# A change to a kernel

A Trainium2 kernel in raw Bass. Each change is traced through the code before it is run; then its result is given, and at the end why.

## The inputs

From the reference program:

~~~python
kernel_name = 'mk_conv_attn_hybrid_d2_conv_nchw512_r4_a742fb'
~~~

The reference program's inputs, by name, type and shape:

~~~text
x: float32 [4, 128, 16, 16]
L0_conv_gn_g: float32 [128]
L0_conv_gn_b: float32 [128]
L0_conv_pin_w: float32 [128, 128]
L0_conv_pin_b: float32 [128]
L0_conv_ln1_g: float32 [128]
L0_conv_ln1_b: float32 [128]
L0_conv_vproj_w: float32 [128, 128]
L0_conv_vproj_b: float32 [128]
L0_conv_mvp_w: float32 [128, 128]
L0_conv_mvp_b: float32 [128]
L0_conv_soff_w: float32 [128, 128]
L0_conv_soff_b: float32 [128]
L0_conv_attw_w: float32 [128, 64]
L0_conv_attw_b: float32 [64]
L0_conv_mop_w: float32 [128, 128]
L0_conv_mop_b: float32 [128]
L0_conv_dout_w: float32 [128, 128]
L0_conv_dout_b: float32 [128]
L0_conv_ln3_g: float32 [128]
L0_conv_ln3_b: float32 [128]
L0_conv_geglu_w: float32 [128, 1024]
L0_conv_geglu_b: float32 [1024]
L0_conv_dense_w: float32 [512, 128]
L0_conv_dense_b: float32 [128]
L0_conv_pout_w: float32 [128, 128]
L0_conv_pout_b: float32 [128]
L1_attn_wq: float32 [128, 128]
L1_attn_wk: float32 [128, 128]
L1_attn_wv: float32 [128, 128]
L1_attn_wproj: float32 [128, 128]
L1_ffn_gate_weight: float32 [16, 128]
L1_ffn_w1: float32 [16, 512, 128]
L1_ffn_w2: float32 [16, 128, 512]
~~~

## The kernel

This version passes the check below. Parts that the changes do not touch are left out, as marked.

~~~python
from contextlib import ExitStack
import concourse.bass as bass
from concourse import mybir
ALU = mybir.AluOpType
ACT = mybir.ActivationFunctionType
AX_X = mybir.AxisListType.X
F32 = mybir.dt.float32
BF16 = mybir.dt.bfloat16
F32R = mybir.dt.float32r
U32 = mybir.dt.uint32
I32 = mybir.dt.int32
P = 128
B, C, HW = 4, 128, 256
T = B * HW
TILES = T // P
HALF = T // 2
NH, DH, NP = 8, 16, 8
HP = NH * NP
GROUPS = 8
# ... lines 20 to 26 stand in the diff
EPS = 1e-5
ROUND = 1.5 * 2 ** 23
def columns(**widths):
    at, where = 0, {}
    for name, n in widths.items():
        where[name] = (at, at + n)
# ... lines 33 to 43 stand in the diff
        def sem(name):
            return ctx.enter_context(nc.semaphore(name))
        ps = ctx.enter_context(nc.psum_tensor("ps", [P, 8, 512], F32))
        ones_mean = sb("ones_mean", [P, P])
        ident = sb("ident", [P, P])
# ... lines 49 to 55 left out
        own_i = sb("own_i", [P, E, E], I32)
        own_f = sb("own_f", [P, E, E])
        eps_c = sb("eps_c", [P, 1])
# ... lines 59 to 70 stand in the diff
        arena = sb("arena", [P, E * FT * P])
        w2_sb = arena[:, :].rearrange("f (n d) -> f n d", d=P)
        def W(name):
            a, b = WAT[name]
            return w_sb[:, a:b]
# ... lines 76 to 81 left out
        def tok(name):
            return sb(name, [P, TILES, C])
        x_sb = sb("x_sb", [P, T])
# ... lines 85 to 87 left out
        q_c = sb("q_c", [P, T])
# ... lines 89 to 92 left out
        gelu_g = sb("gelu_g", [P, 2, HALF])
        ff = sb("ff", [P, GE, T])
        x1_k = tok("x1_k")
        z1 = q_c
# ... lines 97 to 120 left out
        proj = sb("proj", [P, TILES, 3 * HP])
# ... lines 122 to 132 left out
        wk3 = sb("wk3", [P, TILES, HP, NK])
        terms_t = sb("terms_t", [P, 2, T], BF16)
        val = sb("val", [P, B, NH, NK, DH])
        n_val = B * NH * NK * DH
        hot_words = 2 * NP * HALF // 2
        hot = arena[:, 0:hot_words].bitcast(BF16).rearrange("r (u p b q) -> r u p b q", u=2, p=NP, b=B)
        val_p = [arena[:, hot_words + i * n_val // 2:hot_words + (i + 1) * n_val // 2].bitcast(BF16).rearrange(
            "r (b h k d) -> r b h k d", b=B, h=NH, k=NK) for i in range(PARTS)]
        at_r = hot_words + PARTS * n_val // 2
        val_r = arena[:, at_r:at_r + n_val].rearrange("r (b h k d) -> r b h k d", b=B, h=NH, k=NK)
# ... lines 143 to 158 stand in the diff
        top = sb("top", [P, TILES, 8])
        top_i = sb("top_i", [P, TILES, 8], U32)
        top_f = sb("top_f", [P, TILES, TOPK])
# ... lines 162 to 167 left out
        gap = sb("gap", [P, TILES])
# ... lines 169 to 172 left out
        route = sb("route", [P, TILES, E])
        route_t = val[0:E, :, :, :, :].rearrange("e b h k d -> e (b h k d)")[:, 0:T]
        cnt = sb("cnt", [P, E])
# ... lines 176 to 183 stand in the diff
        h_col = sb("h_col", [P, 2, FT, E])
        y_mean = sb("y_mean", [E, P])
# ... lines 186 to 192 stand in the diff
        gn_moments, gn_grouped, gn_varied, gn_stded, xn_ready = sems(
            "gn_moments gn_grouped gn_varied gn_stded xn_ready")
        pin_mm, t0_ready, fuse_mm, fuse_ready = sems("pin_mm t0_ready fuse_mm fuse_ready")
        lns = {n: {k: sem(f"{n}_{k}") for k in ("var", "std", "rstd", "norm", "turned", "out")}
               for n in ("ln1", "ln3", "lna", "lnf")}
        proj_mm, proj_ready, val_mm, val_ready, val_p0, val_r1, val_p1 = sems(
            "proj_mm proj_ready val_mm val_ready val_p0 val_r1 val_p1")
        logit_sub, logit_exp, x_abs, hat_x_ready, rest_ready, y_abs, hat_y_ready = sems(
            "logit_sub logit_exp x_abs hat_x_ready rest_ready y_abs hat_y_ready")
        terms_ready, terms_mm, terms_t_ready, wk3_ready = sems("terms_ready terms_mm terms_t_ready wk3_ready")
        dist_mm, hot_ready, g_ready, g_free, prod_free = sems("dist_mm hot_ready g_ready g_free prod_free")
        msda_mm, msda_c_ready, out_mm, t1_ready, t1_mm, t1_c_ready = sems(
# ... lines 205 to 214 stand in the diff
            "lg_mm gap_ready e2_ready route_ready rt_mm route_t_ready cnt_mm")
        z2_parted, w1h_ready, w1_parted, mb_mm, xm_ready, h_mm, h_used = sems(
            "z2_parted w1h_ready w1_parted mb_mm xm_ready h_mm h_used")
        hmean_ready, hcol_ready, y_mm, y_ready, moe_mm, y_out_ready = sems(
            "hmean_ready hcol_ready y_mm y_ready moe_mm y_out_ready")
        def half(t, h):
            return t[:, h * HALF:(h + 1) * HALF]
        def four(t, h):
            return t[:, 4 * h:4 * h + 4, :].rearrange("k t c -> k (t c)")
        def rows4(t):
# ... lines 225 to 231 stand in the diff
            a = WAT["attw"][1]
            for b in range(B):
                sp.dma_start(x_sb[:, b * HW:(b + 1) * HW], x[b]).then_inc(ld_x[b], 16)
            sp.dma_start(v_sb[:, :], vectors).then_inc(ld_v, 16)
# ... lines 236 to 244 stand in the diff
            sp.dma_start(w2_sb, w2_t).then_inc(ld_w2, 16)
            with sp.Fori(0, E // 2 - 1) as i:
                for n in range(2):
                    sp.wait_ge(w1_parted, 2 * i + n + 1)
                    sp.dma_start(w1_sb[:, n, :], w1_t[bass.ds(2 * i + 2 + n, 1)].rearrange("e d f -> (e d) f")).then_inc(
                        ld_w1[n], 16)
            for h in range(2):
                sp.wait_ge(y_out_ready, h + 1)
                sp.dma_start(out[2 * h:2 * h + 2].rearrange("b c l -> c b l"),
                             half(y_out, h).rearrange("c (b l) -> c b l", b=2)).then_inc(stored, 16)
# ... lines 255 to 271 stand in the diff
                                    base=0, pattern=[[-1, P]], channel_multiplier=1).then_inc(consts, 1)
            nc.gpsimd.iota(row_i[:, :], pattern=[[0, 1]], base=0, channel_multiplier=1).then_inc(consts, 1)
            nc.gpsimd.iota(expert_i[:, :], pattern=[[1, E]], base=0, channel_multiplier=0).then_inc(consts, 1)
# ... lines 275 to 277 left out
            s3 = sel[:, :, :, :].rearrange("k h p j -> k (h p) j")
            nc.gpsimd.iota(s3, pattern=[[0, 4 * NP], [-2, P]], base=0, channel_multiplier=0,
                           allow_small_or_imprecise_dtypes=True).then_inc(sel_ready, 1)
            for k, (op, fill) in enumerate([(ALU.is_equal, 0.0), (ALU.not_equal, 1.0), (ALU.not_equal, 1.0)]):
# ... lines 282 to 301 stand in the diff
                nc.gpsimd.tensor_copy(half(z2_h, h).bitcast(F32R), half(z2, h)).then_inc(z2_parted, 1)
            for h in range(2):
                pool.wait_ge(z2_parted, h + 1)
                nc.gpsimd.tensor_tensor(half(z2_l, h), half(z2, h), half(z2_h, h), ALU.subtract).then_inc(z2_parted, 1)
            with pool.Fori(0, E // 2) as i:
                for n in range(2):
                    pool.wait_ge(ld_w1[n], 16 * i + 16)
                    pool.wait_ge(h_mm, 2 * FT * i + FT * n + FT)
                    nc.gpsimd.tensor_tensor(w1_h[:, n, :], w1_sb[:, n, :],
                                            one_c[:, 0:1].to_broadcast([P, F]), ALU.mult).then_inc(w1h_ready, 1)
# ... lines 312 to 316 left out
        def _(act):
            def ln_std_of(s):
                for h in range(2):
                    act.wait_ge(s["var"], h + 1)
                    nc.scalar.activation(ln_std[:, 4 * h:4 * h + 4], ln_mv[:, 4 * h:4 * h + 4, 1], ACT.Sqrt,
                                         bias=eps_c[:, 0:1]).then_inc(s["std"], 1)
            def ln_out(s, bank, dst, gain=1.0, bias=0.0):
                for h in range(2):
                    act.wait_ge(s["turned"], 4 * (h + 1))
                    nc.scalar.activation(half(dst, h), ps[:, bank + h, :], ACT.Identity,
                                         scale=gain, bias=bias).then_inc(s["out"], 1)
# ... lines 328 to 343 left out
            for k in range(NK):
                nc.scalar.activation(hat_y[:, k, :, :], y_rest[:, :, :], ACT.Abs,
                                     bias=shift_c[:, k:k + 1]).then_inc(y_abs, 1)
            for k in range(NK):
                act.wait_ge(y_abs, k + 1)
                nc.scalar.activation(hat_y[:, k, :, :], hat_y[:, k, :, :], ACT.Relu,
                                     scale=-1.0, bias=1.0).then_inc(hat_y_ready, 1)
# ... lines 351 to 354 left out
            def one_hots(i, u):
                act.wait_ge(g_ready, 4 * i + 2 * u + 1)
                for c in range(NP // 2):
                    act.wait_ge(dist_mm, 8 * i + 4 * u + c + 1)
                    nc.scalar.activation(hot[:, u, 2 * c:2 * c + 2, :, :],
                                         ps[:, 2 * (c % 2):2 * (c % 2) + 2, :].rearrange("r p (b q) -> r p b q", b=B),
                                         ACT.Relu, scale=-1.0, bias=one_less_sq[:, 0:1]).then_inc(hot_ready, 1)
# ... lines 362 to 364 left out
            for h in range(2):
                act.wait_ge(msda_mm, 4 * (h + 1))
                nc.scalar.activation(half(msda_c, h), ps[:, h, :], ACT.Copy).then_inc(msda_c_ready, 1)
            ln_std_of(lns["ln3"])
            ln_out(lns["ln3"], 4, hn, V("ln3_g"), V("ln3_b"))
            n = 0
            for j in range(GE):
                for h in range(2):
# ... lines 373 to 375 left out
                    nc.scalar.activation(gelu_g[:, n % 2, :], ps[:, n % 2, :], ACT.Gelu,
                                         bias=V("geglu_b", GE + j)).then_inc(gelu_ready, 1)
                    n += 1
            for h in range(2):
                act.wait_ge(t1_mm, 4 * (h + 1))
# ... lines 381 to 398 stand in the diff
            ln_std_of(lns["lnf"])
            ln_out(lns["lnf"], 2, z2)
            for h in range(2):
                act.wait_ge(x2_mm, 4 * (h + 1))
                nc.scalar.activation(half(x2_c, h), ps[:, 6 + h, :], ACT.Copy).then_inc(x2_c_ready, 1)
            act.wait_ge(gap_ready, 1)
            nc.scalar.activation(e2[:, :], gap[:, :], ACT.Exp).then_inc(e2_ready, 1)
            with act.Fori(0, E // 2) as i:
                for n in range(2):
                    for f in range(FT):
                        act.wait_ge(h_mm, 2 * FT * i + FT * n + f + 1 + H_CREDIT)
# ... lines 410 to 413 left out
                        act.wait_ge(h_used, 2 * FT * i + FT * n + f + 1 + FREE_CREDIT)
        @block.vector
        def _(dve):
            count = [0]
            def link(ins):
                count[0] += 1
                ins.then_inc(dve_step, 1)
                dve.wait_ge(dve_step, count[0])
            def ln_stats(s, src, h):
                for t in range(4 * h, 4 * h + 4):
                    ins = nc.vector.bn_stats(ln_st[:, t, :], src[:, t, :])
                link(ins)
                for t in range(4 * h, 4 * h + 4):
                    ins = nc.vector.bn_aggr(ln_mv[:, t, :], ln_st[:, t, :])
# ... lines 428 to 442 left out
            for b in range(B):
                dve.wait_ge(ld_x[b], 16)
                ins = nc.vector.bn_stats(gn_st[:, b, :], x_sb[:, b * HW:(b + 1) * HW])
            link(ins)
            for b in range(B):
                ins = nc.vector.bn_aggr(gn_mv[:, b, :], gn_st[:, b, :])
# ... lines 449 to 461 left out
            for b in range(B):
                cols = slice(b * HW, (b + 1) * HW)
                nc.vector.tensor_scalar(xn[:, cols], x_sb[:, cols], gn_scale[:, b:b + 1], gn_shift[:, b:b + 1],
                                        ALU.mult, ALU.add).then_inc(xn_ready, 1)
            for n, name in enumerate(("vproj_b", "mop_b", "dense_b")):
                nc.vector.tensor_scalar(bias_c[:, n, :], ones_mean[:, :], float(P), V(name),
                                        ALU.mult, ALU.mult).then_inc(dve_consts, 1)
            dve.wait_ge(ld_r, 16)
            for h in range(2):
                dve.wait_ge(pin_mm, 4 * (h + 1))
                nc.vector.tensor_tensor(t0_k[:, 4 * h:4 * h + 4, :], psum4(h), rows4(R("pin_b")), ALU.add).then_inc(t0_ready, 1)
                dve.wait_ge(t0_ready, h + 1)
                ln_stats(lns["ln1"], t0_k, h)
            dve.wait_ge(consts, CONSTS)
            nc.vector.tensor_copy(ident_b[:, :], ident[:, :])
            nc.vector.tensor_copy(expert_f[:, :], expert_i[:, :])
            nc.vector.tensor_scalar(own_f[:, :, :], own_i[:, :, :], 0.0, None, ALU.is_equal)
            link(nc.vector.tensor_copy(row_f[:, :], row_i[:, :]))
# ... lines 480 to 485 stand in the diff
            nc.vector.tensor_tensor(b_val[:, :], ps[:, 4, 256:384], R("mvp_b"), ALU.add).then_inc(fuse_ready, 1)
            nc.vector.tensor_tensor(b_out[:, :], ps[:, 4, 384:512], R("dout_b"), ALU.add).then_inc(fuse_ready, 1)
            nc.vector.tensor_copy(w_dp[:, :, :], psum4(5)).then_inc(fuse_ready, 1)
            nc.vector.tensor_tensor(b_dp[:, :], ps[:, 6, 0:128], R("pout_b"), ALU.add).then_inc(fuse_ready, 1)
            for t in range(TILES):
                dve.wait_ge(proj_mm, 2 * (t // 2) + 2)
                nc.vector.tensor_tensor(proj[:, t, :], ps[:, 4 + t // 2, 256 * (t % 2):256 * (t % 2) + 3 * HP],
                                        r_sb[:, RAT["soff_b"][0]:RAT["attw_b"][1]], ALU.add).then_inc(proj_ready, 1)
            dve.wait_ge(proj_ready, TILES)
            link(nc.vector.tensor_scalar(y_half[:, :, :], proj[:, :, HP:2 * HP], 0.5, (HW - 3) / 4, ALU.mult, ALU.add))
            link(nc.vector.tensor_scalar(y_half[:, :, :], y_half[:, :, :], 0.0, float(HW // 2 - 1), ALU.max, ALU.min))
            link(nc.vector.tensor_scalar(pair[:, :, :], y_half[:, :, :], ROUND, -ROUND, ALU.add, ALU.add))
# ... lines 498 to 558 left out
            for h in range(2):
                nc.vector.tensor_tensor(t0_k[:, 4 * h:4 * h + 4, :], t0_k[:, 4 * h:4 * h + 4, :], rows4(b_out[:, :]),
                                        ALU.add).then_inc(t0_ready, 1)
            for h in range(2):
                dve.wait_ge(out_mm, 4 * (h + 1))
                dve.wait_ge(t0_ready, 3 + h)
                nc.vector.tensor_tensor(t1_k[:, 4 * h:4 * h + 4, :], psum4(2 + h), t0_k[:, 4 * h:4 * h + 4, :],
                                        ALU.add).then_inc(t1_ready, 1)
# ... lines 567 to 570 left out
            for j in range(GE):
                for h in range(2):
                    dve.wait_ge(gelu_ready, n + 1)
                    dve.wait_ge(lin_mm, n + 1)
                    nc.vector.scalar_tensor_tensor(out=half(ff[:, j, :], h), in0=ps[:, 2 + n % 2, :],
                                                   scalar=V("geglu_b", j), in1=gelu_g[:, n % 2, :],
                                                   op0=ALU.add, op1=ALU.mult).then_inc(ff_ready, 1)
                    n += 1
            for h in range(2):
                dve.wait_ge(x1_mm, 4 * (h + 1))
                nc.vector.tensor_tensor(x1_k[:, 4 * h:4 * h + 4, :], psum4(4 + h), rows4(b_dp[:, :]), ALU.add).then_inc(x1_ready, 1)
# ... lines 582 to 621 stand in the diff
                                        ALU.add).then_inc(x2_ready, 1)
                dve.wait_ge(x2_ready, h + 1)
                ln_stats(lns["lnf"], x2_k, h)
            ln_apply(lns["lnf"], x2_k)
            dve.wait_ge(lg_mm, 1)
            link(nc.vector.tensor_copy(lg[:, :, :], ps[:, 4, 0:TILES * E].rearrange("t (n e) -> t n e", e=E)))
            for t in range(TILES):
                ins = nc.vector.max(top[:, t, :], lg[:, t, :])
            link(ins)
            nc.vector.tensor_tensor(gap[:, :], top[:, :, 1], top[:, :, 0], ALU.subtract).then_inc(gap_ready, 1)
            for t in range(TILES):
                ins = nc.vector.max_index(top_i[:, t, :], top[:, t, :], lg[:, t, :])
            link(ins)
            link(nc.vector.tensor_copy(top_f[:, :, :], top_i[:, :, 0:TOPK]))
            ex = expert_f[:, :].unsqueeze(1).to_broadcast([P, TILES, E])
# ... lines 637 to 643 stand in the diff
            nc.vector.memset(lmax[:, 0:1], 0.0).then_inc(h_mm, H_CREDIT)
            nc.vector.memset(lmax[:, 1:2], 0.0).then_inc(h_used, FREE_CREDIT)
            nc.vector.memset(lmax[:, 2:3], 0.0).then_inc(y_mm, Y_CREDIT)
            def masked(e, n):
                dve.wait_ge(h_mm, FT * e + FT)
                for h in range(2):
                    dve.wait_ge(mb_mm, 2 * e + h + 1)
                    nc.vector.tensor_tensor(half(xm_h[:, n, :], h), half(z2_h, h), ps[:, h, :], ALU.mult)
                    nc.vector.tensor_tensor(half(xm_l[:, n, :], h), half(z2_l, h), ps[:, h, :],
                                            ALU.mult).then_inc(xm_ready, 1)
            def means(e, n):
                dve.wait_ge(h_used, FT * e + FT + FREE_CREDIT)
                dve.wait_ge(y_mm, e + 1)
                nc.vector.tensor_scalar(h_mean[:, n, :], h_sum[:, bass.ds(e, 1), :].rearrange("p e f -> p (e f)"),
                                        inv_cnt[:, bass.ds(e, 1)], None, ALU.mult).then_inc(hmean_ready, 1)
                dve.wait_ge(hmean_ready, e + 1)
                nc.vector.tensor_tensor(h_col[:, n, :, :], h_mean[:, n, :].unsqueeze(2).to_broadcast([P, FT, E]),
                                        own_f[:, bass.ds(e, 1), :].to_broadcast([P, FT, E]),
                                        ALU.mult).then_inc(hcol_ready, 1)
# ... lines 663 to 696 left out
        def _(pe):
# ... lines 698 to 702 left out
            def tile_of(bank, t):
                return ps[:, bank + t // 4, P * (t % 4):P * (t % 4) + P]
# ... lines 705 to 714 left out
                nc.tensor.matmul(ps[:, 5, j * P:(j + 1) * P], W("denseT")[:, j * P:(j + 1) * P], W("pout"))
# ... lines 716 to 721 left out
            nc.tensor.matmul(ps[:, 6, 0:128], bias_c[:, 2, :], W("pout")).then_inc(fuse_mm, 1)
# ... lines 723 to 747 left out
            def distances(i, u, c):
                pe.wait_ge(hot_ready, 8 * i + 4 * u + c + 1)
                for p in (2 * c, 2 * c + 1):
                    ins = nc.tensor.matmul(ps[:, 2 * (c % 2) + p % 2, :],
# ... lines 752 to 755 left out
            def gather(i, u, b):
# ... lines 757 to 760 left out
                for p in range(NP):
                    for s in range(PARTS):
                        rhs = val_p[s][:, b, bass.ds(i, 1), :, :].rearrange("r h k d -> r (h k d)")
                        ins = nc.tensor.matmul(ps[:, 4 + b, p * NK * DH:(p + 1) * NK * DH], hot[:, u, p, b, :], rhs,
# ... lines 765 to 795 left out
            for t in range(TILES):
                pe.wait_ge(t1_ready, t // 4 + 1)
                nc.tensor.transpose(tile_of(6, t), t1_k[:, t, :], ident[:, :]).then_inc(t1_mm, 1)
            turn(lns["ln3"], 4)
            n = 0
            geglu = W("geglu")
            for j in range(GE):
                for h in range(2):
                    pe.wait_ge(lns["ln3"]["out"], h + 1)
                    if n >= 2:
                        pe.wait_ge(gelu_ready, n - 1)
                    nc.tensor.matmul(ps[:, n % 2, :], geglu[:, (GE + j) * P:(GE + j + 1) * P], half(hn, h)).then_inc(gate_mm, 1)
                    if n >= 2:
                        pe.wait_ge(ff_ready, n - 1)
                    nc.tensor.matmul(ps[:, 2 + n % 2, :], geglu[:, j * P:(j + 1) * P], half(hn, h)).then_inc(lin_mm, 1)
                    n += 1
            for t in range(TILES):
                cols = slice(t * P, (t + 1) * P)
                nc.tensor.matmul(tile_of(4, t), x_sb[:, cols], ident[:, :], start=True, stop=False)
                pe.wait_ge(t1_c_ready, t // 4 + 1)
                nc.tensor.matmul(tile_of(4, t), t1_c[:, cols], W("pout"), start=False, stop=False)
                for j in range(GE):
                    pe.wait_ge(ff_ready, 2 * j + t // 4 + 1)
# ... lines 819 to 875 stand in the diff
            attend(B - 2, 0, False)
            attend(B - 1, 1, True)
            pe.wait_ge(o_ready, B + 1)
            for t in range(TILES):
                nc.tensor.transpose(tile_of(4, t), o_tok[:, t, :, :].rearrange("q h d -> q (h d)"),
                                    ident[:, :]).then_inc(ot_mm, 1)
            for t in range(TILES):
                pe.wait_ge(o_c_ready, t // 4 + 1)
                nc.tensor.matmul(tile_of(0, t), o_c[:, t * P:(t + 1) * P], W("wproj")).then_inc(ap_mm, 1)
            turn(lns["lnf"], 2)
            for t in range(TILES):
                pe.wait_ge(x2_ready, t // 4 + 1)
                nc.tensor.transpose(tile_of(6, t), x2_k[:, t, :], ident[:, :]).then_inc(x2_mm, 1)
            for t in range(TILES):
                pe.wait_ge(lns["lnf"]["out"], t // 4 + 1)
# ... lines 891 to 897 stand in the diff
            pe.wait_ge(x2_c_ready, 2)
            for t in range(TILES):
                ins = nc.tensor.matmul(ps[:, 7, 0:E], ones_mean[:, :], chosen[:, t, :], start=(t == 0), stop=(t == TILES - 1))
            ins.then_inc(cnt_mm, 1)
            nc.tensor.matmul(ps[0:E, 6, 0:P], zero_c[:, :], ident[:, :], start=True, stop=False, skip_group_check=True)
            def choose(e):
                for h in range(2):
                    if not (isinstance(e, int) and e == 0):
                        pe.wait_ge(xm_ready, 2 * e + h - 1)
                    nc.tensor.matmul(ps[:, h, :], ident_b[:, bass.ds(e, 1)].to_broadcast([P, P]),
                                     half(chosen_t, h)).then_inc(mb_mm, 1)
            def hidden(e, n):
                pe.wait_ge(w1_parted, e + 1)
                pe.wait_ge(xm_ready, 2 * e + 2)
                for f in range(FT):
                    pe.wait_ge(h_used, FT * e + f + 1)
                    c = 2 + 2 * (f % 2)
                    cols = slice(f * P, (f + 1) * P)
                    for h in range(2):
# ... lines 917 to 919 left out
                        ins = nc.tensor.matmul(o, w1_l[:, n, cols], half(xm_h[:, n, :], h), start=False, stop=True)
                    ins.then_inc(h_mm, 1)
            def mean_out(e, n):
                pe.wait_ge(hcol_ready, e + 1)
                for f in range(FT):
                    ins = nc.tensor.matmul(ps[0:E, 6, 0:P], h_col[:, n, f, :],
# ... lines 926 to 947 left out
            for t in range(TILES):
                nc.tensor.transpose(ps[0:E, t // 4, P * (t % 4):P * (t % 4) + P], route[:, t, :],
                                    ident[:, :]).then_inc(rt_mm, 1)
# ... lines 951 to 954 left out
            pe.wait_ge(h_used, E * FT + FREE_CREDIT)
            for h in range(2):
                nc.tensor.matmul(ps[:, 2 + h, :], y_mean[:, :], half(route_t, h)).then_inc(moe_mm, 1)
def kernel(**inputs):
    import numpy as np
    import concourse.bacc as bacc
    from concourse.bass_utils import run_bass_kernel_spmd as run
# ... lines 962 to 973 stand in the diff
    arrays = dict(
        x=a["x"].reshape(B, C, HW),
# ... lines 976 to 983 stand in the diff
    nc = bacc.Bacc("TRN2", target_bir_lowering=False, num_devices=1)
    feeds, args = {}, []
    for name, v in arrays.items():
        v = np.ascontiguousarray(v)
        feeds[f"in_{name}"] = v
        args.append(nc.dram_tensor(f"in_{name}", v.shape, F32, kind="ExternalInput").ap())
    out = nc.dram_tensor("out", (B, C, HW), F32, kind="ExternalOutput").ap()
    build(nc, *args, out)
    r = run(nc, [feeds], core_ids=[0])
    return r.results[0]["out"].reshape(B, C, 16, 16)
~~~

## The check

Each version is built for the chip and then run in the instruction-level simulator with its race detector on. The run must end, and the outputs must be finite and agree with the reference within bounds. A version can fail by a data race, a semaphore race, a deadlock, NaN or inf, wrong values, a read of memory that it has not written, or a refusal by the build. The simulator fills memory that was never written with NaN and refuses most reads of bytes that still belong to an earlier tile.

## Change 1, to the kernel above

~~~diff
--- before.py
+++ after.py
@@ -20,7 +20,9 @@
 NK = 3
 PARTS = 3
 AH, AD = 8, 16
-AD1 = AD + 1
+HROWS = 64
+SPLIT = 3 * AD
+PAIRS = AH // 2
 E, TOPK, F = 16, 2, 512
 FT = F // P
 GE = 4
@@ -33,11 +35,11 @@
         at += n
     return where, at
 WAT, WTOTAL = columns(pin=C, vprojT=C, mvp=C, soff=2 * HP, attw=HP, mopT=C, dout=C,
-                      geglu=2 * GE * P, denseT=GE * P, pout=C, wv=C, wproj=C, gate=E)
+                      geglu=2 * GE * P, denseT=GE * P, pout=C, wq=AH * HROWS, wk=AH * HROWS, wv=C, wproj=C, gate=E)
 VAT, VTOTAL = columns(gn_g=1, gn_b=1, ln1_g=1, ln1_b=1, vproj_b=1, mop_b=1,
                       ln3_g=1, ln3_b=1, geglu_b=2 * GE, dense_b=1)
 RAT, RTOTAL = columns(mvp_b=C, soff_b=2 * HP, attw_b=HP, pin_b=C, dout_b=C, pout_b=C)
-def build(nc, x, weights, vectors, rows, wq_t, wk_t, w1_t, w2_t, out):
+def build(nc, x, weights, vectors, rows, w1_t, w2_t, out):
     with ExitStack() as ctx:
         def sb(name, shape, dt=F32):
             return ctx.enter_context(nc.sbuf_tensor(name, shape, dt))
@@ -59,12 +61,15 @@
         one_c = sb("one_c", [P, 1])
         zero_c = sb("zero_c", [P, E])
         shift_c = sb("shift_c", [P, NK])
+        row_groups = sb("row_groups", [P, 2, 4])
+        row_group = sb("row_group", [P, 4])
+        raw_by = sb("raw_by", [P, 2])
+        high_by = sb("high_by", [P, 2])
+        pick = sb("pick", [AH, AH], F32R)
         sel = sb("sel", [P, 4, NP, P], BF16)
         w_sb = sb("w_sb", [P, WTOTAL])
         v_sb = sb("v_sb", [P, VTOTAL])
         r_sb = sb("r_sb", [P, RTOTAL])
-        wq_sb = sb("wq_sb", [P, AH, 32])
-        wk_sb = sb("wk_sb", [P, AH, 32])
         w1_sb = sb("w1_sb", [P, 2, F])
         w1_h = sb("w1_h", [P, 2, F], F32R)
         w1_l = sb("w1_l", [P, 2, F], F32R)
@@ -143,16 +148,17 @@
         prod = hat_y[:, :, :, :].rearrange("q k t r -> q (k t r)").rearrange(
             "q (s b n d) -> q s b n d", s=2, b=2, d=DH)
         msda = sb("msda", [P, TILES, NH, DH])
-        qp = ff[:, 0:2, :]
-        kp = ff[:, 2:4, :]
-        qb = gelu_g[:, :, :].rearrange("c s (g t) -> c s g t", g=2)
-        kb = x_sb[:, :].rearrange("c (s g t) -> c s g t", s=2, g=2)
-        v_tok = sb("v_tok", [P, TILES, AH, AD1])
-        nmax = sb("nmax", [P, 4, 2])
-        prob = proj[:, :, :].rearrange("q t n -> q (t n)")[:, 0:2 * 2 * HW].rearrange(
-            "q (s t k) -> q s t k", s=2, t=2)
-        prob_t = wk3[:, :, :, :].rearrange("q t n k -> q (t n k)")[:, 0:2 * 4 * P].rearrange(
-            "k (s a q) -> k s a q", s=2, a=4)
+        xm_h = sb("xm_h", [P, 2, T], F32R)
+        xm_l = sb("xm_l", [P, 2, T], F32R)
+        qkp = [t[:, :, :].rearrange("c s (n t) -> c s n t", n=PAIRS) for t in (xm_h, xm_l)]
+        v_k = sel[:, :, :, :].rearrange("k h p j -> k (h p j)").bitcast(F32)[:, 0:T].rearrange(
+            "k (t c) -> k t c", c=C)
+        v_wide = ff[:, :, :].rearrange("k a t -> k (a t)").rearrange("k (s t h c) -> k s t h c", s=2, t=2, h=AH)
+        nmax = sb("nmax", [P, 2, AH])
+        nmax_t = sb("nmax_t", [AH, 2, HW], F32R)
+        prob_t = wk3[:, :, :, :].rearrange("q t n k -> q (t n k)")[:, 0:2 * 2 * HW].rearrange(
+            "k (s c) -> k s c", s=2)
+        o_raw = proj[:, :, :].rearrange("q t n -> q (t n)")[:, 0:2 * HW]
         inv_sum = sb("inv_sum", [P, 2, AH])
         o_tok = msda
         lg = sb("lg", [P, TILES, E])
@@ -176,8 +182,6 @@
         inv_cnt = sb("inv_cnt", [P, E])
         z2_h = nrm[:, :, :].rearrange("c t k -> c (t k)")
         z2_l = t0_k[:, :, :].rearrange("c t k -> c (t k)")
-        xm_h = sb("xm_h", [P, 2, T], F32R)
-        xm_l = sb("xm_l", [P, 2, T], F32R)
         silu_junk = y_half[:, :, :].bitcast(BF16).rearrange("f a b -> f (a b)")
         h_sum = sb("h_sum", [P, E, FT])
         h_mean = sb("h_mean", [P, 2, FT])
@@ -186,7 +190,7 @@
         def sems(names):
             return [sem(n) for n in names.split()]
         ld_x = [sem(f"ld_x{b}") for b in range(B)]
-        ld_v, ld_r, ld_wa, ld_wb, ld_qk, ld_w2 = sems("ld_v ld_r ld_wa ld_wb ld_qk ld_w2")
+        ld_v, ld_r, ld_wa, ld_wb, ld_w2 = sems("ld_v ld_r ld_wa ld_wb ld_w2")
         ld_w1 = sems("ld_w1_even ld_w1_odd")
         stored, pool_step, dve_step, consts, sel_ready, dve_consts = sems(
             "stored pool_step dve_step consts sel_ready dve_consts")
@@ -205,10 +209,11 @@
             "msda_mm msda_c_ready out_mm t1_ready t1_mm t1_c_ready")
         gate_mm, lin_mm, gelu_ready, ff_ready, x1_mm, x1_ready = sems(
             "gate_mm lin_mm gelu_ready ff_ready x1_mm x1_ready")
-        q_mm, k_mm, q_ready, k_ready, v_mm, v_ready, qb_ready = sems(
-            "q_mm k_mm q_ready k_ready v_mm v_ready qb_ready")
-        sc_mm, nmax_ready, prob_ready, pt_mm, pt_ready, pv_mm = sems(
-            "sc_mm nmax_ready prob_ready pt_mm pt_ready pv_mm")
+        qk_mm, high_ready, qk_ready, v_mm, v_ready, v_zeroed, v_placed = sems(
+            "qk_mm high_ready qk_ready v_mm v_ready v_zeroed v_placed")
+        sc_mm, nmax_ready, nt_mm, nmax_t_ready, st_mm, prob_ready, pv_mm = sems(
+            "sc_mm nmax_ready nt_mm nmax_t_ready st_mm prob_ready pv_mm")
+        o_raw_ready, turn_mm = sems("o_raw_ready turn_mm")
         inv_ready, o_ready, ot_mm, o_c_ready, ap_mm, x2_ready, x2_mm, x2_c_ready = sems(
             "inv_ready o_ready ot_mm o_c_ready ap_mm x2_ready x2_mm x2_c_ready")
         lg_mm, gap_ready, e2_ready, route_ready, rt_mm, route_t_ready, cnt_mm = sems(
@@ -225,7 +230,7 @@
             return t.unsqueeze(1).to_broadcast([P, 4, P])
         def psum4(bank):
             return ps[:, bank, :].rearrange("k (t c) -> k t c", t=4)
-        HOT_CREDIT, G_CREDIT, FREE_CREDIT, H_CREDIT, Y_CREDIT = 2, 3, 2, 2 * FT, 2
+        HOT_CREDIT, G_CREDIT, FREE_CREDIT, H_CREDIT, Y_CREDIT, O_CREDIT = 2, 3, 2, 2 * FT, 2, 1
         block = ctx.enter_context(nc.Block())
         @block.sync
         def _(sp):
@@ -236,9 +241,6 @@
             sp.dma_start(w_sb[:, 0:a], weights[:, 0:a]).then_inc(ld_wa, 16)
             sp.dma_start(r_sb[:, :], rows.to_broadcast([P, RTOTAL])).then_inc(ld_r, 16)
             sp.dma_start(w_sb[:, a:], weights[:, a:]).then_inc(ld_wb, 16)
-            sp.wait_ge(pool_step, 2)
-            sp.dma_start(wq_sb[:, :, 0:AD], wq_t).then_inc(ld_qk, 16)
-            sp.dma_start(wk_sb[:, :, 0:AD], wk_t).then_inc(ld_qk, 16)
             for n in range(2):
                 sp.dma_start(w1_sb[:, n, :], w1_t[n]).then_inc(ld_w1[n], 16)
             sp.wait_ge(g_ready, 4 * NH + G_CREDIT)
@@ -255,17 +257,15 @@
             sp.wait_ge(stored, 32)
         @block.gpsimd
         def _(pool):
-            nc.gpsimd.memset(wq_sb[:, :, :], 0.0).then_inc(pool_step, 1)
-            nc.gpsimd.memset(wk_sb[:, :, :], 0.0).then_inc(pool_step, 1)
             nc.gpsimd.memset(one_c[:, :], 1.0)
             nc.gpsimd.memset(ident[:, :], 0.0).then_inc(pool_step, 1)
             nc.gpsimd.memset(group_mean[:, :], GROUPS / C).then_inc(pool_step, 1)
-            pool.wait_ge(pool_step, 4)
+            pool.wait_ge(pool_step, 2)
             gm = group_mean[:, :].rearrange("c (g i) -> c g i", g=GROUPS)
             per = C // GROUPS
             nc.gpsimd.affine_select(out=gm, in_=gm, compare_op=ALU.is_ge, fill=0.0, base=0,
                                     pattern=[[-per, GROUPS], [0, per]], channel_multiplier=1).then_inc(pool_step, 1)
-            pool.wait_ge(pool_step, 5)
+            pool.wait_ge(pool_step, 3)
             nc.gpsimd.affine_select(out=gm, in_=gm, compare_op=ALU.is_ge, fill=0.0, base=per - 1,
                                     pattern=[[per, GROUPS], [0, per]], channel_multiplier=-1).then_inc(consts, 1)
             nc.gpsimd.affine_select(out=ident[:, :], in_=ident[:, :], compare_op=ALU.not_equal, fill=1.0,
@@ -282,20 +282,26 @@
                 pool.wait_ge(sel_ready, k + 1)
                 nc.gpsimd.affine_select(out=sel[:, :, :, :], in_=sel[:, :, :, :], compare_op=op, fill=fill, base=-NP * k,
                                         pattern=[[-32, 4], [-1, NP], [0, P]], channel_multiplier=1).then_inc(sel_ready, 1)
-            nc.gpsimd.memset(v_tok[:, :, :, :], 1.0).then_inc(pool_step, 1)
-            def stage(b, slot):
-                nc.gpsimd.tensor_tensor(qb[:, slot, :, :], qp[:, :, bass.ds(b * HW, HW)],
-                                        one_c[:, 0:1].unsqueeze(2).to_broadcast([P, 2, HW]), ALU.mult)
-                nc.gpsimd.tensor_tensor(kb[:, slot, :, :], kp[:, :, bass.ds(b * HW, HW)],
-                                        one_c[:, 0:1].unsqueeze(2).to_broadcast([P, 2, HW]), ALU.mult).then_inc(qb_ready, 1)
-            pool.wait_ge(q_ready, 4)
-            pool.wait_ge(k_ready, 4)
-            stage(0, 0)
-            stage(1, 1)
+            pool.wait_ge(x1_mm, TILES)
+            for slot in range(2):
+                nc.gpsimd.memset(v_wide[:, slot, :, :, :], 0.0).then_inc(v_zeroed, 1)
+                pool.wait_ge(v_zeroed, slot + 1)
+                for i in range(4):
+                    nc.gpsimd.memset(v_wide[:, slot, :, i::4, 32 * i + AD:32 * i + AD + 1], 1.0)
+            def place_values(b, slot):
+                for i in range(4):
+                    ins = nc.gpsimd.tensor_tensor(
+                        v_wide[:, slot, :, i::4, 32 * i:32 * i + AD],
+                        v_k[:, bass.ds(2 * b, 2), :].rearrange("k t (h d) -> k t h d", h=AH)[:, :, i::4, :],
+                        one_c[:, 0:1].unsqueeze(2).unsqueeze(3).to_broadcast([P, 2, 2, AD]), ALU.mult)
+                ins.then_inc(v_placed, 1)
+            pool.wait_ge(v_ready, 2)
+            place_values(0, 0)
+            place_values(1, 1)
             with pool.Fori(1, B // 2) as i:
                 for n in range(2):
-                    pool.wait_ge(sc_mm, 2 * AH * i + AH * n - AH)
-                    stage(2 * i + n, n)
+                    pool.wait_ge(pv_mm, 2 * AH * i + AH * n - AH + FREE_CREDIT)
+                    place_values(2 * i + n, n)
             nc.gpsimd.memset(chosen_b[:, :, :], 0.0).then_inc(pool_step, 1)
             for h in range(2):
                 pool.wait_ge(lns["lnf"]["out"], h + 1)
@@ -381,18 +387,35 @@
                 nc.scalar.activation(half(t1_c, h), ps[:, 6 + h, :], ACT.Copy).then_inc(t1_c_ready, 1)
             ln_std_of(lns["lna"])
             ln_out(lns["lna"], 6, z1)
+            def high_parts(b, slot, n):
+                act.wait_ge(qk_mm, 4 * b + n + 1)
+                q_or_k, pairs = n // 2, slice(2 * (n % 2), 2 * (n % 2) + 2)
+                nc.scalar.activation(qkp[q_or_k][:, slot, pairs, :],
+                                     ps[:, 6 + n % 2, :].rearrange("c (n t) -> c n t", n=2), ACT.Identity,
+                                     scale=high_by[:, q_or_k:q_or_k + 1]).then_inc(high_ready, 1)
+            def exp_scores(b, h):
+                act.wait_ge(st_mm, AH * b + h + 1)
+                act.wait_ge(pv_mm, AH * b + h + 1)
+                nc.scalar.activation(prob_t[:, h % 2, :], ps[:, 2 + h % 2, :], ACT.Exp).then_inc(prob_ready, 1)
+            def attend(b, slot, last):
+                for h in range(AH):
+                    exp_scores(b, h)
+                    if h in (0, 1) and not last:
+                        for n in (2 * h, 2 * h + 1):
+                            high_parts(b + 1, 1 - slot, n)
+                act.wait_ge(pv_mm, AH * b + AH + FREE_CREDIT)
+                nc.scalar.activation(o_raw, ps[:, 4, :], ACT.Copy).then_inc(o_raw_ready, 1)
+            act.wait_ge(dve_consts, 6)
             for n in range(4):
-                act.wait_ge(q_mm, n + 1)
-                if n == 0:
-                    act.wait_ge(x1_mm, TILES)
-                nc.scalar.activation(half(qp[:, n % 2, :], n // 2), ps[:, n, :], ACT.Copy,
-                                     scale=AD ** -0.5).then_inc(q_ready, 1)
-            with act.Fori(0, B) as b:
-                for h in range(AH):
-                    act.wait_ge(nmax_ready, AH * b + h + 1)
-                    for qt in range(2):
-                        nc.scalar.activation(prob[:, h % 2, qt, :], ps[:, h % 4, qt * HW:(qt + 1) * HW], ACT.Exp,
-                                             bias=nmax[:, h % 4, qt:qt + 1]).then_inc(prob_ready, 1)
+                high_parts(0, 0, n)
+            for h in range(2):
+                act.wait_ge(v_mm, 4 * (h + 1))
+                nc.scalar.activation(v_k[:, 4 * h:4 * h + 4, :].rearrange("k t c -> k (t c)"), ps[:, 2 + h, :], ACT.Copy).then_inc(v_ready, 1)
+            with act.Fori(0, B // 2 - 1) as i:
+                attend(2 * i, 0, False)
+                attend(2 * i + 1, 1, False)
+            attend(B - 2, 0, False)
+            attend(B - 1, 1, True)
             for h in range(2):
                 act.wait_ge(ot_mm, 4 * (h + 1))
                 nc.scalar.activation(half(o_c, h), ps[:, 4 + h, :], ACT.Copy).then_inc(o_c_ready, 1)
@@ -480,6 +503,14 @@
             link(nc.vector.tensor_tensor(one_less_sq[:, :], row_f[:, :], row_f[:, :], ALU.mult))
             nc.vector.tensor_scalar(one_less_sq[:, :], one_less_sq[:, :], -1.0, 1.0, ALU.mult, ALU.add).then_inc(dve_consts, 1)
             ln_apply(lns["ln1"], t0_k)
+            link(nc.vector.tensor_reduce(row_groups[:, :, :], ident[:, :].rearrange("p (u g i) -> p u g i", u=2, g=4),
+                                         AX_X, ALU.add))
+            link(nc.vector.tensor_tensor(row_group[:, :], row_groups[:, 0, :], row_groups[:, 1, :], ALU.add))
+            for n, scale in enumerate((AD ** -0.5, 1.0)):
+                low = row_group[:, n + 1:n + 2]
+                nc.vector.tensor_scalar(raw_by[:, n:n + 1], low, scale, None, ALU.mult)
+                nc.vector.tensor_scalar(high_by[:, n:n + 1], low, -2.0 * scale, scale, ALU.mult, ALU.add)
+            nc.vector.tensor_copy(pick[:, :], ident[0:AH, 0:AH]).then_inc(dve_consts, 1)
             dve.wait_ge(fuse_mm, 1)
             nc.vector.tensor_copy(w_val[:, :], ps[:, 4, 0:128]).then_inc(fuse_ready, 1)
             nc.vector.tensor_copy(w_out[:, :], ps[:, 4, 128:256]).then_inc(fuse_ready, 1)
@@ -582,40 +613,49 @@
                 dve.wait_ge(x1_ready, h + 1)
                 ln_stats(lns["lna"], x1_k, h)
             ln_apply(lns["lna"], x1_k)
-            for n in range(4):
-                dve.wait_ge(k_mm, n + 1)
-                nc.vector.tensor_copy(half(kp[:, n % 2, :], n // 2), ps[:, 4 + n, :]).then_inc(k_ready, 1)
-            dve.wait_ge(pool_step, 6)
-            for h in range(2):
-                dve.wait_ge(v_mm, 4 * (h + 1))
-                nc.vector.tensor_copy(v_tok[:, 4 * h:4 * h + 4, :, 0:AD],
-                                      ps[:, h, :].rearrange("t (k h d) -> t k h d", k=4, h=AH)).then_inc(v_ready, 1)
-            nc.vector.memset(gap[:, 4:5], 0.0).then_inc(o_ready, 1)
+            nc.vector.memset(gap[:, 4:5], 0.0).then_inc(prob_ready, FREE_CREDIT)
+            nc.vector.memset(gap[:, 5:6], 0.0).then_inc(pv_mm, FREE_CREDIT)
+            nc.vector.memset(gap[:, 6:7], 0.0).then_inc(o_raw_ready, O_CREDIT)
+            nc.vector.memset(gap[:, 7:8], 0.0).then_inc(o_ready, O_CREDIT)
+            def parts(b, slot, n):
+                dve.wait_ge(high_ready, 4 * b + n + 1)
+                q_or_k, pairs = n // 2, slice(2 * (n % 2), 2 * (n % 2) + 2)
+                to = qkp[q_or_k][:, slot, pairs, :]
+                nc.vector.scalar_tensor_tensor(out=to, in0=ps[:, 6 + n % 2, :].rearrange("c (n t) -> c n t", n=2),
+                                               scalar=raw_by[:, q_or_k:q_or_k + 1], in1=to.bitcast(F32),
+                                               op0=ALU.mult, op1=ALU.add).then_inc(qk_ready, 1)
             def row_max(b, h):
                 dve.wait_ge(sc_mm, AH * b + h + 1)
-                nc.vector.tensor_reduce(nmax[:, h % 4, :], ps[:, h % 4, :].rearrange("q (t k) -> q t k", t=2),
+                nc.vector.tensor_reduce(nmax[:, :, h], ps[:, h % 2, :].rearrange("q (t k) -> q t k", t=2),
                                         AX_X, ALU.max, negate=True).then_inc(nmax_ready, 1)
-            def attend(b, last):
-                for h in range(AH):
-                    dve.wait_ge(pt_mm, AH * b + h + 1)
-                    nc.vector.tensor_copy(prob_t[:, h % 2, :, :],
-                                          ps[:, 4 + h % 2, :].rearrange("k (a q) -> k a q", a=4)).then_inc(pt_ready, 1)
-                    if h + 2 < AH:
-                        row_max(b, h + 2)
-                    elif not last:
-                        row_max(b + 1, h + 2 - AH)
-                dve.wait_ge(pv_mm, AH * b + AH)
-                o_ps = ps[:, 6, 0:2 * AH * AD1].rearrange("q (t h d) -> q t h d", t=2, h=AH)
+            def max_rows(b, slot):
+                dve.wait_ge(nt_mm, b + 1)
+                nc.vector.tensor_copy(nmax_t[:, slot, :], ps[0:AH, 0, 0:HW]).then_inc(nmax_t_ready, 1)
+            def attend(b, slot, last):
+                if not last:
+                    for n in range(4):
+                        parts(b + 1, 1 - slot, n)
+                    for h in range(AH):
+                        row_max(b + 1, h)
+                    max_rows(b + 1, 1 - slot)
+                dve.wait_ge(turn_mm, b + 1)
+                o_ps = ps[:, 5, :].rearrange("q (t h c) -> q t h c", t=2, h=AH)
                 nc.vector.reciprocal(inv_sum[:, :, :], o_ps[:, :, :, AD]).then_inc(inv_ready, 1)
                 dve.wait_ge(inv_ready, b + 1)
                 nc.vector.tensor_tensor(o_tok[:, bass.ds(2 * b, 2), :, :], o_ps[:, :, :, 0:AD],
                                         inv_sum[:, :, :].unsqueeze(3).to_broadcast([P, 2, AH, AD]),
                                         ALU.mult).then_inc(o_ready, 1)
-            row_max(0, 0)
-            row_max(0, 1)
-            with dve.Fori(0, B - 1) as b:
-                attend(b, False)
-            attend(B - 1, True)
+            dve.wait_ge(dve_consts, 6)
+            for n in range(4):
+                parts(0, 0, n)
+            for h in range(AH):
+                row_max(0, h)
+            max_rows(0, 0)
+            with dve.Fori(0, B // 2 - 1) as i:
+                attend(2 * i, 0, False)
+                attend(2 * i + 1, 1, False)
+            attend(B - 2, 0, False)
+            attend(B - 1, 1, True)
             for h in range(2):
                 dve.wait_ge(ap_mm, 4 * (h + 1))
                 nc.vector.tensor_tensor(x2_k[:, 4 * h:4 * h + 4, :], psum4(h), x1_k[:, 4 * h:4 * h + 4, :],
@@ -637,7 +677,7 @@
             nc.vector.tensor_tensor(oh1[:, :, :], ex, top_f[:, :, 0:1].to_broadcast([P, TILES, E]), ALU.is_equal)
             link(nc.vector.tensor_tensor(oh2[:, :, :], ex, top_f[:, :, 1:2].to_broadcast([P, TILES, E]), ALU.is_equal))
             link(nc.vector.tensor_tensor(chosen[:, :, :], oh1[:, :, :], oh2[:, :, :], ALU.add))
-            dve.wait_ge(pool_step, 7)
+            dve.wait_ge(pool_step, 4)
             nc.vector.tensor_copy(chosen_b[:, :, 0:E], chosen[:, :, :]).then_inc(route_ready, 1)
             dve.wait_ge(rt_mm, TILES)
             nc.vector.tensor_copy(chosen_t[:, :], ps[:, 5, :].bitcast(BF16)).then_inc(route_t_ready, 1)
@@ -819,57 +859,91 @@
                     ins = nc.tensor.matmul(tile_of(4, t), ff[:, j, cols], w_dp[:, j, :], start=False, stop=(j == GE - 1))
                 ins.then_inc(x1_mm, 1)
             turn(lns["lna"], 6)
-            pe.wait_ge(ld_qk, 32)
-            for w, bank, done in ((wq_sb, 0, q_mm), (wk_sb, 4, k_mm)):
-                for n in range(4):
-                    g, h = n % 2, n // 2
-                    pe.wait_ge(lns["lna"]["out"], 2 if bank else h + 1)
-                    nc.tensor.matmul(ps[:, bank + n, :], w[:, 4 * g:4 * g + 4, :].rearrange("c h d -> c (h d)"),
-                                     half(z1, h)).then_inc(done, 1)
-            for t in range(TILES):
-                pe.wait_ge(q_ready, t // 4 + 1)
-                nc.tensor.matmul(tile_of(0, t), z1[:, t * P:(t + 1) * P], W("wv")).then_inc(v_mm, 1)
+            def project(b, n):
+                if not (isinstance(b, int) and b == 0 and n < 2):
+                    pe.wait_ge(qk_ready, 4 * b + n - 1)
+                w = W(("wq", "wk")[n // 2])
+                for j in range(2):
+                    at_w = (2 * (n % 2) + j) * P
+                    ins = nc.tensor.matmul(ps[:, 6 + n % 2, j * HW:(j + 1) * HW], w[:, at_w:at_w + P],
+                                           z1[:, bass.ds(b * HW, HW)])
+                ins.then_inc(qk_mm, 1)
+            def head(slot, q_or_k, h):
+                r = HROWS * (h % 2)
+                return qkp[q_or_k][r:r + SPLIT, slot, h // 2, :]
             def scores(b, slot, h):
-                r = 32 * (h % 4)
                 if h == 0:
-                    pe.wait_ge(qb_ready, b + 1)
+                    pe.wait_ge(qk_ready, 4 * b + 4)
+                if h == 0 and not (isinstance(b, int) and b == 0):
+                    pe.wait_ge(nmax_t_ready, b)
+                if h >= 2:
+                    pe.wait_ge(nmax_ready, AH * b + h - 1)
                 for t in range(2):
-                    ins = nc.tensor.matmul(ps[:, h % 4, t * HW:(t + 1) * HW], qb[r:r + AD, slot, h // 4, t * P:(t + 1) * P],
-                                           kb[r:r + AD, slot, h // 4, :])
+                    ins = nc.tensor.matmul(ps[:, h % 2, t * HW:(t + 1) * HW], head(slot, 0, h)[:, t * P:(t + 1) * P],
+                                           head(slot, 1, h))
                 ins.then_inc(sc_mm, 1)
-            def turn_probs(b, h):
-                pe.wait_ge(prob_ready, 2 * AH * b + 2 * (h + 1))
-                for a in range(4):
-                    kt, qt = a // 2, a % 2
-                    ins = nc.tensor.transpose(ps[:, 4 + h % 2, a * P:(a + 1) * P],
-                                              prob[:, h % 2, qt, kt * P:(kt + 1) * P], ident[:, :])
-                ins.then_inc(pt_mm, 1)
-            def weigh_values(b, h):
-                pe.wait_ge(pt_ready, AH * b + h + 1)
+            def turn_max(b):
+                pe.wait_ge(nmax_ready, AH * b + AH)
+                for t in range(2):
+                    ins = nc.tensor.transpose(ps[0:AH, 0, t * P:(t + 1) * P], nmax[:, t, :], ident[:, :])
+                ins.then_inc(nt_mm, 1)
+            def scores_t(b, slot, h):
                 if h == 0:
-                    pe.wait_ge(o_ready, b + 1)
-                for qt in range(2):
-                    at_o = (qt * AH + h) * AD1
-                    for kt in range(2):
-                        ins = nc.tensor.matmul(ps[:, 6, at_o:at_o + AD1], prob_t[:, h % 2, 2 * kt + qt, :],
-                                               v_tok[:, bass.ds(2 * b + kt, 1), h, :].rearrange("k t d -> k (t d)"),
-                                               start=(kt == 0), stop=(kt == 1))
+                    pe.wait_ge(nmax_t_ready, b + 1)
+                pe.wait_ge(prob_ready, AH * b + h + 1)
+                for t in range(2):
+                    o = ps[:, 2 + h % 2, t * HW:(t + 1) * HW]
+                    nc.tensor.matmul(o, pick[:, h:h + 1].to_broadcast([AH, P]), nmax_t[:, slot, :], start=True, stop=False)
+                    ins = nc.tensor.matmul(o, head(slot, 1, h)[:, t * P:(t + 1) * P], head(slot, 0, h), start=False, stop=True)
+                ins.then_inc(st_mm, 1)
+            def weigh_values(b, slot, h):
+                pe.wait_ge(prob_ready, AH * b + h + 1 + FREE_CREDIT)
+                if h == 0:
+                    pe.wait_ge(v_placed, b + 1)
+                    pe.wait_ge(o_raw_ready, b + O_CREDIT)
+                for t in range(2):
+                    ins = nc.tensor.matmul(ps[:, 4, (h // 4) * HW:(h // 4 + 1) * HW], v_wide[:, slot, t, h, :],
+                                           prob_t[:, h % 2, t * HW:(t + 1) * HW],
+                                           start=(h % 4 == 0 and t == 0), stop=(h % 4 == 3 and t == 1))
                 ins.then_inc(pv_mm, 1)
+            def turn_out(b):
+                pe.wait_ge(o_raw_ready, b + 1 + O_CREDIT)
+                pe.wait_ge(o_ready, b + O_CREDIT)
+                for t in range(2):
+                    for g in range(2):
+                        at_t = (2 * t + g) * P
+                        ins = nc.tensor.transpose(ps[:, 5, at_t:at_t + P],
+                                                  o_raw[:, g * HW + t * P:g * HW + (t + 1) * P], ident[:, :])
+                ins.then_inc(turn_mm, 1)
             def attend(b, slot, last):
                 for h in range(AH):
-                    turn_probs(b, h)
+                    if not last:
+                        if h < 2:
+                            project(b + 1, 2 * h)
+                            project(b + 1, 2 * h + 1)
+                        elif h < 6:
+                            scores(b + 1, 1 - slot, 2 * h - 4)
+                            scores(b + 1, 1 - slot, 2 * h - 3)
+                        elif h == 6:
+                            turn_max(b + 1)
+                    weigh_values(b, slot, h)
                     if h + 2 < AH:
-                        scores(b, slot, h + 2)
+                        scores_t(b, slot, h + 2)
                     elif not last:
-                        scores(b + 1, 1 - slot, h + 2 - AH)
-                    if h > 0:
-                        weigh_values(b, h - 1)
-                weigh_values(b, AH - 1)
+                        scores_t(b + 1, 1 - slot, h + 2 - AH)
+                turn_out(b)
+            pe.wait_ge(lns["lna"]["out"], 2)
+            for n in range(4):
+                project(0, n)
+            for t in range(TILES):
+                nc.tensor.matmul(tile_of(2, t), z1[:, t * P:(t + 1) * P], W("wv")).then_inc(v_mm, 1)
+            pe.wait_ge(dve_consts, 6)
+            for h in range(AH):
+                scores(0, 0, h)
+            turn_max(0)
             pe.wait_ge(v_ready, 2)
-            pe.wait_ge(q_ready, 4)
-            pe.wait_ge(k_ready, 4)
-            scores(0, 0, 0)
-            scores(0, 0, 1)
+            scores_t(0, 0, 0)
+            scores_t(0, 0, 1)
             with pe.Fori(0, B // 2 - 1) as i:
                 attend(2 * i, 0, False)
                 attend(2 * i + 1, 1, False)
@@ -891,7 +965,7 @@
                 ins = nc.tensor.matmul(ps[:, 4, t * E:(t + 1) * E], z2[:, t * P:(t + 1) * P], W("gate"))
             ins.then_inc(lg_mm, 1)
             pe.wait_ge(route_ready, 1)
-            pe.wait_ge(pool_step, 7)
+            pe.wait_ge(pool_step, 4)
             for t in range(TILES):
                 nc.tensor.transpose(ps[:, 5, 64 * t:64 * t + 64].bitcast(BF16), chosen_b[:, t, :],
                                     ident_b[:, :]).then_inc(rt_mm, 1)
@@ -962,12 +1036,15 @@
     a = {n: np.asarray(v) for n, v in inputs.items()}
     def L(n):
         return a["L0_conv_" + n]
+    def thrice(w):
+        heads = w.T.reshape(C, AH, AD)
+        return np.concatenate([heads] * 3 + [np.zeros_like(heads)], axis=2).reshape(C, AH * HROWS)
     soff_w = L("soff_w").reshape(C, HP, 2).transpose(0, 2, 1).reshape(C, 2 * HP)
     soff_b = L("soff_b").reshape(HP, 2).transpose(1, 0).reshape(2 * HP)
     parts = dict(pin=L("pin_w"), vprojT=L("vproj_w").T, mvp=L("mvp_w"), soff=soff_w, attw=L("attw_w"),
                  mopT=L("mop_w").T, dout=L("dout_w"), geglu=L("geglu_w"),
                  denseT=L("dense_w").T,
-                 pout=L("pout_w"), wv=a["L1_attn_wv"].T, wproj=a["L1_attn_wproj"].T, gate=a["L1_ffn_gate_weight"].T)
+                 pout=L("pout_w"), wq=thrice(a["L1_attn_wq"]), wk=thrice(a["L1_attn_wk"]), wv=a["L1_attn_wv"].T, wproj=a["L1_attn_wproj"].T, gate=a["L1_ffn_gate_weight"].T)
     vecs = {n: L(n).reshape(-1, P).T for n in VAT}
     rows = dict(mvp_b=L("mvp_b"), soff_b=soff_b, attw_b=L("attw_b"), pin_b=L("pin_b"), dout_b=L("dout_b"),
                 pout_b=L("pout_b"))
@@ -976,8 +1053,6 @@
         weights=np.concatenate([parts[n] for n in WAT], axis=1),
         vectors=np.concatenate([vecs[n] for n in VAT], axis=1),
         rows=np.concatenate([rows[n] for n in RAT]).reshape(1, RTOTAL),
-        wq_t=a["L1_attn_wq"].T.reshape(C, AH, AD),
-        wk_t=a["L1_attn_wk"].T.reshape(C, AH, AD),
         w1_t=a["L1_ffn_w1"].transpose(0, 2, 1),
         w2_t=a["L1_ffn_w2"].transpose(2, 0, 1).reshape(FT, P, E, C).transpose(1, 2, 0, 3).reshape(P, E * FT, C),
     )
~~~

### Trace

1. Hunks in order.
- Constants `HROWS`, `SPLIT`, `PAIRS`; `AD1` leaves.
- `wq` and `wk` (512 columns each) join `w_sb`; `build` loses two arguments.
- New tiles: `row_groups`, `row_group`, `raw_by`, `high_by`, `pick`.
- `xm_h`/`xm_l` move up and become `qkp`; `v_k` lies on `sel`, `v_wide` on `ff`, `prob_t` on `wk3`, `o_raw` on `proj`; `nmax_t` is new.
- Semaphores renamed, `O_CREDIT` added.
- SP loses the wq/wk loads.
- Pool counts drop by two, then `v_wide` is zeroed and filled.
- ACT: high parts, v copy, exp, `o_raw`.
- DVE: constants, parts, maxima, normalisation.
- PE: projection, scores, transposed scores, value product, turn.
- `pool_step` 7 becomes 4. The host adds `thrice`.

2. Space. Added: 4096 bytes in `w_sb`, 2048 in `nmax_t`, roughly 130 of small tiles. Removed: 2048 for wq/wk and 4352 for `v_tok`. Use does not grow.

3. `pool_step`. The ident memset and `group_mean` memset give 2, matching `wait_ge(pool_step, 2)`. The first affine_select gives 3, matching the next wait. `chosen_b` gives 4, matching both later waits. The removed `pool_step, 6` wait belonged to `v_tok`.

4. Is the split right? `ident` viewed as (u 2, g 4, i 16) and summed gives 1 where (p%64)//16 == g. For q, low is group 1: `high_by` is -s there and s elsewhere; `raw_by` is s in group 1, else 0. ACT writes rounded s·x or its negative. DVE adds s·x in group 1, leaving the low part. For k, low is group 2. The 48 rows sum qh·kh + ql·kh + qh·kl. `thrice` yields 64 rows per head, the last 16 zero, so pair h//2 at row 64·(h%2) matches `head`. The scale 0.25 is a power of two. Both writers have an F32R output, and the in-place read is bitcast to F32. Values hold.

5. `dve_consts` 6. Printed increments are three for `bias_c`, one for `one_less_sq`, and the new one. The sixth would be in left-out lines; they are not shown, so this stays slightly open.

6. Banks 6 and 7. `project(b,n)` waits `qk_ready >= 4b+n-1`, so item n-2 was consumed by DVE, itself after ACT's `high_ready`. Item (0,2) waits 1; item (1,0) waits 3. ACT and DVE never hold one bank together: ACT's next read of it needs a new `qk_mm`. The first write waits for `lna` out 2.

7. `qkp` slots. ACT overwrites slot 1-slot for b+1 after `qk_mm`, issued in attend(b). The last reader, scores_t(b-1,7), went out at h=5 of attend(b-1). The tensor engine page says matmuls complete in program order, so the overwrite is safe.

8. Maxima. `scores` for h>=2 waits `nmax_ready >= 8b+h-1`, freeing bank h%2. `turn_max` needs 8b+8, then writes bank 0 rows 0:8. Next-batch head 0 waits `nmax_t_ready >= b`. `row_max(b+1,h)` rewrites `nmax` only after a `sc_mm` that follows turn_max(b). `nmax_t` alternates slots, with scores_t(b-1) readers earlier on PE. Rounding the maximum to F32R shifts all keys of a query equally, so it cancels in the quotient.

9. Credits. `prob_ready` starts at 2: scores_t(h) waits h+1, so exp h-2 is done. Its ACT increments follow `st_mm`, which needs the credit first. `pv_mm` starts at 2: exp h waits h+1, so product h-2 is done and `prob_t[h%2]` is free. PE increments need prob_ready 3, hence exp 0, hence this credit. `o_raw_ready` starts at 1: weigh(b,0) waits b+1. ACT's increment needs pv_mm 10, after that wait. No wait accepts a wrong increment.

10. Could the queues lock? PE in attend(0): h=0 issues project(1,0) and (1,1), already at qk_ready 4, then weigh 0 after exp 0. At h=1 project(1,2) wants 5; ACT does high parts 0 and 1 right after exp 0, which depends only on st_mm 1. project(1,3) wants 6, likewise. At h=2 scores want 8; high parts 2 and 3 follow exp 1, whose st_mm 2 was issued before the loop. At h=3..5 row maxima serve. At h=6 turn_max wants 16, then scores_t(1,0) wants nmax_t_ready 2; DVE reaches this before waiting turn_mm 1. turn_out(0) wants o_raw_ready 2, from pv_mm 10. Middle b=1, inside the one loop trip, repeats this. Last b=3 skips the b+1 work in all three engines alike. No cycle appears.

11. Values. Pool zeroes `v_wide` (2·2·8·128 = 4096, all of `ff`) after x1_mm 8, the last reader. The ones land in column 32i+16 after `v_zeroed`. `place_values` shapes are [P,2,2,16] on each side. `v_k` takes 1024 floats of `sel`'s 2048; the distance products that read `sel` precede v_mm on PE. In Pool's loop i=1, n=0 waits 16-8+2 = 10, all eight products of batch 0; n=1 waits 18. Each Pool core touches only its own partitions here, so the cross-core hazard is absent.

12. Bank 4. Start occurs at h=0 and h=4 with t=0. The second start clears bits for the bank but not data, and group 0 is finished. M is 128, so all rows are written before ACT copies. `turn_out` puts (2t+g)·128 + 32i + c, the layout of `o_ps` "(t h c)" with c=32; column 16 is the sum. Bank 5 reuse waits o_ready b+1. `o_raw` is rewritten only after pv_mm of a batch issued past turn_out(b-1).

13. Banks 2 and 3. v uses them, and scores_t follows v_ready 2. Is the accumulation legal across row tiles? The `pick` product has K=8 at row 0; odd heads follow with K=48 at row 64 in the same bank, with no wait. The Trainium skill's PSUM page warns that different row tiles of one tiling mode writing one bank collide. Eight rows suggest a 32-row tile and 48 a 64-row tile, which are different modes; the skill gives no measurement for that. PE order completes the start first. Whether the simulator flags it remains the chief doubt.

14. Tails. The ot_mm transposes wait o_ready 5 = 1+4. Banks 0 and 1 for wproj were last read by row maxima, long before. `gap[:, 4:8]` is rewritten later on the same DVE queue, behind the waits in `link`. `pick` is read after dve_consts 6 with both operands F32R, and a step-0 stationary operand is also used in `choose`.

15. Weighing: counts, slots, layouts and arithmetic close. The riskiest new access is the paired write into bank 2 + h%2 in `scores_t`; its reuse is closed by `pe.wait_ge(prob_ready, AH * b + h + 1)`. The row-tile warning and the unseen `dve_consts` increment keep some doubt. The forecast is a pass.

Verdict before the run: it passes the check (chance of passing: 73 in 100).

### Result

The version passed the check.

## Why change 1 passed

A near version failed with a data race:

~~~text
RaceCondition: Single-core race (core 0)
READ(q_c) without proper synchronization with prior op WRITE(q_c) which is Activation instruction #101, but this READ is only synchronized with Activation instructions through #100.
Prior Instruction I-335 : ACT Activation wait:S[lna_turned]>=4 out=[dt.float32@q_c_set:[[1024, 128], [1, 512]]] in=[dt.float32@ps_set+3072:[[4096, 128], [1, 512]], 0, 1, 0] func=ActivationFunctionType.Identity  update:S[lna_out]++1
[cut]
~~~

From that version to this one:

~~~diff
--- before.py
+++ after.py
@@ -933,8 +933,8 @@
                         scores_t(b + 1, 1 - slot, h + 2 - AH)
                 turn_out(b)
+            pe.wait_ge(lns["lna"]["out"], 2)
             for n in range(4):
                 project(0, n)
             for t in range(TILES):
-                pe.wait_ge(lns["lna"]["out"], t // 4 + 1)
                 nc.tensor.matmul(tile_of(2, t), z1[:, t * P:(t + 1) * P], W("wv")).then_inc(v_mm, 1)
             pe.wait_ge(dve_consts, 6)
~~~

The easiest break was the first read of `z1`, which is `q_c`. `project(0, n)` takes `z1[:, bass.ds(b * HW, HW)]`, for b = 0 columns 0 to 255. ACT writes those in `ln_out(lns["lna"], 6, z1)`, whose h = 0 pass fills columns 0 to 511 and raises `lna_out` to 1. Inside `project` the only wait is on `qk_ready`, skipped for b = 0 and n < 2. So nothing in the helper orders that read. The line that does is `pe.wait_ge(lns["lna"]["out"], 2)` before the four projections. It covers both halves, hence also the `wv` products and every later batch on the in-order PE queue.

The near version waited with `t // 4 + 1` only inside the `wv` loop, after the projections. Its message names I-335, an Identity activation waiting `lna_turned` >= 4, writing 512 columns of `q_c`, and incrementing `lna_out`: the h = 0 pass, Activation #101. The reader was ordered only through #100. The message does not name the reader; it is likely `project(0, 0)`. The deciding rule comes from the code and the message: a read on another engine needs a wait that shows the write complete, here one on the writer's increment.

The trace in hindsight. The forecast was right. Step 6 decided it: "The first write waits for `lna` out 2" names the wait that closes the near version's race, though it is given there for the writes of banks 6 and 7. No step traces the read of `z1`, and step 15 ranked `scores_t` as riskiest.
Step 10 is false in "exp 0, which depends only on st_mm 1": it also waits `pv_mm` >= 1, met by the credit of 2.
Step 14 is false in "Banks 0 and 1 for wproj were last read by row maxima": bank 0 was last read by the `max_rows` copy, which PE waits for through `nmax_t_ready`.
Steps 5 and 11 rest partly on left-out lines (the sixth `dve_consts` increment, the readers of `sel`); the run settles that the count reaches 6. The row-tile doubt of step 13 is settled for the simulator only; the chip was not run.

To carry over. When new matmuls are put ahead of a loop that held the wait for their shared input, check that the wait on the producer's increment stands before the first new reader, above all where a helper skips its own wait on the first trip.
